# A change to a kernel

A Trainium2 kernel in raw Bass. Each change is traced through the code before it is run; then its result is given, and at the end why.

## The inputs

From the reference program:

~~~python
kernel_name = 'mk_seq_postln_d1_jaxref_r4_3487b8'
~~~

The reference program's inputs, by name, type and shape:

~~~text
L0_attn_x: float32 [8, 512, 256]
L0_attn_c_attn_w: float32 [768, 256]
L0_attn_c_attn_b: float32 [768]
L0_attn_q2l_w: float32 [32, 16]
L0_attn_q2l_b: float32 [32]
L0_attn_kv2l_w: float32 [32, 16]
L0_attn_kv2l_b: float32 [32]
L0_attn_l2o_w: float32 [16, 32]
L0_attn_l2o_b: float32 [16]
L0_attn_wqk_w: float32 [32, 32]
L0_attn_wqk_b: float32 [32]
L0_attn_cproj_w: float32 [256, 256]
L0_attn_cproj_b: float32 [256]
L0_ffn_norm_g: float32 [256]
L0_ffn_norm_b: float32 [256]
L0_ffn_slot_g: float32 [256]
L0_ffn_slot_b: float32 [256]
L0_ffn_scale: float32 [1]
L0_ffn_slot_embeds: float32 [16, 64, 256]
L0_ffn_Wg: float32 [16, 256, 512]
L0_ffn_bg: float32 [16, 512]
L0_ffn_Wu: float32 [16, 256, 512]
L0_ffn_bu: float32 [16, 512]
L0_ffn_Wd: float32 [16, 512, 256]
L0_ffn_bd: float32 [16, 256]
~~~

## The kernel

This version passes the check below. Parts that the changes do not touch are left out, as marked.

~~~python
import concourse.bass as bass
from concourse import mybir
B, T, C = 8, 512, 256
H, HD, L = 16, 16, 32
E, S, F, DO = 16, 64, 512, 256
P = 128
GH = P // L
G = H // GH
NT = T // P
NC = C // P
NS = E * S // P
NF = F // P
# ... lines 13 to 21 left out
QUAD = 4
GROUP_SLOTS = 8
SPAN = G * GROUP_SLOTS
MAX_UNITS = ((0, 0, 4), (1, 0, 4), (2, 0, 2), (2, 2, 2), (3, 0, 2), (3, 2, 2))
EXP_UNITS = ((0, 0, 2), (0, 2, 2), (1, 0, 2), (1, 2, 2), (2, 0, 4), (3, 0, 4))
# ... lines 27 to 31 left out
POOL_AT = {"sin": -27.31, "add": -23.69, "klo": -21.17, "mask": 1.94, "bias": 41.5}
SP_AT = {"xt": -66.0, "x": 31.25, "stack": -19.9, "store": 89.0}
def order(at, front=(), last=(), join=()):
    todo = []
    def add(slot, step):
        todo.append((slot + at[step[0]], len(todo), step))
    for b in range(B):
        for name in at:
            if name in ("lat", "wqk", "neg", "yT", "khi", "qhi", "y", "shuffle", "cos", "qlo", "negmax", "sin", "add", "klo", "stack", "place"):
                for g in range(G):
                    add(SPAN * b + GROUP_SLOTS * g, (name, b, g))
            elif name in ("max", "exp"):
                for g in range(G):
                    for u in range(len(MAX_UNITS)):
                        add(SPAN * b + GROUP_SLOTS * g + UNIT_SLOTS * u, (name, b, g, u))
            elif name in ("pv", "mask"):
                for g in range(G):
                    for j in range(NT):
                        add(SPAN * b + GROUP_SLOTS * g + UNIT_SLOTS * EXP_LAST[j], (name, b, g, j))
            elif name in ("seT", "seh", "sel"):
                for c in range(NC if b == 0 else 0):
                    add(0, (name, b, c))
            elif name not in ("wv", "wlat", "blat", "kvrows", "slotg", "senorm", "sestat", "sescale") or b == 0:
                add(SPAN * b, (name, b))
    attention = [step for _, _, step in sorted(todo)]
    steps, n = [], 0
    for w in range(-2, B):
        for name, ahead, *more in (last if w == B - 1 else front):
            b = ahead if name == "weight" else w + ahead
            if 0 <= b < B:
                left = join[n] if n < len(join) else 0
                while len(attention) > left:
                    steps.append(attention.pop(0))
                steps.append((name, b, *more))
                n += 1
    return steps + attention
def fills(steps):
    free, left = list(range(RING)), [0] * QUAD
    slot_of, turn_of = {}, {}
    last = max(n for n, s in enumerate(steps) if s[0] in MISC_STEPS + ("pv",))
    for n, s in enumerate(steps):
        if n == last:
            free.insert(0, RING)
        if s[0] in PAIR_STEPS:
            r = free.pop(0)
            free.append(r)
# ... lines 78 to 105 stand in the diff
    ALU, ACT, AX = mybir.AluOpType, mybir.ActivationFunctionType, mybir.AxisListType
    pe_steps = order(PE_AT, PE_FRONT, PE_LAST, PE_JOIN)
    slot_of, turn_of, FILLS = fills(pe_steps)
# ... lines 109 to 111 left out
    c2_dram = nc.dram_tensor("c2_dram", (B, P, NS * T), f32).ap()
    sl_dram = nc.dram_tensor("sl_dram", (E, P, NC, B, S), f32).ap()
    KB = 1024
    at = [(nc.sbuf_base + 63) // 64 * 64]
    def place(name, shape, dt, offset=None):
        size = 2 if dt == bf16 else 4
        for n in shape[1:]:
            size *= n
        size = (size + 31) // 32 * 32
        base = at[0] if offset is None else offset
        if offset is None:
            at[0] += size
        assert base + size <= nc.sbuf_usable_end, (name, base + size)
        return nc.alloc_sbuf_tensor_at(name, shape, dt, offset=base)
    ident = place("ident", [P, P], f32)
    rowsum_r = place("rowsum_r", [P, B, NT], f32)
    const_end = at[0]
    ng = place("ng", [P, NC], f32)
    nb_ = place("nb_", [P, NC], f32)
# ... lines 131 to 141 left out
    lat = place("lat", [P, 2, T], f32)
# ... lines 143 to 166 left out
    blat = place("blat", [P, 2, G], f32)
    cpb = place("cpb", [P, C], f32)
    negmax_at = at[0]
    negmax = place("negmax", [P, G, 2, GH, NT], f32)
    zeros = place("zeros", [P, GH, NT], f32)
    mx = place("mx", [P, G, GH, NT], f32)
# ... lines 173 to 177 left out
    sg = place("sg", [P, NC], f32)
    sb_ = place("sb_", [P, NC], f32)
    ss = place("ss", [P, 1], f32)
# ... lines 181 to 189 stand in the diff
    kvr = place("kvr", [L, P], f32)
    l2r = place("l2r", [L, P], f32)
    l2b = place("l2b", [1, P], f32)
# ... lines 193 to 201 left out
    se = place("se", [P, NS, C], f32, temp_at + 18 * KB)
    seT = place("seT", [P, NC, E * S], f32, temp_at + 26 * KB)
    at[0] = attn_at
    z = [place(f"z{i + 1}", [P, NT, C], f32) for i in range(2)]
    zh = [place(f"zh{i}", [P, NT, C], f32r) for i in range(2)]
    zl = [place(f"zl{i}", [P, NT, C], f32r) for i in range(2)]
    xn = place("xn", [P, NC, T], f32)
    xnh = place("xnh", [P, NC, T], f32r)
    xnl = place("xnl", [P, NC, T], f32r)
    s1s, c1, dh, dl = [], [], [], []
# ... lines 212 to 220 left out
    e2 = [place(f"e2{i}", [P, 2, T], f32) for i in range(4)]
# ... lines 222 to 225 left out
    sls = [place(f"sls{i}", [P, NC, 512], f32) for i in range(2)]
# ... lines 227 to 262 left out
    c2 = [place(f"c2{i}", [P, NS, T], f32, raw_at[i]) for i in range(2)]
# ... lines 264 to 270 left out
    ring = [nc.alloc_psum_tensor(f"ring{r}", [P, 2, 512], f32) for r in range(RING)]
    tail = nc.alloc_psum_tensor("tail", [P, 2, 512], f32)
    misc, ybank = tail[:, 0, :], tail[:, 1, :]
    pairs = ring + [tail]
    sem = nc.alloc_semaphore
# ... lines 276 to 280 left out
    pair_filled = [sem(f"pair_filled{r}") for r in range(QUAD)]
    pair_drained = [sem(f"pair_drained{r}") for r in range(QUAD)]
    misc_filled, misc_drained = sem("misc_filled"), sem("misc_drained")
    y_filled, y_drained = sem("y_filled"), sem("y_drained")
# ... lines 285 to 288 left out
    stacked = [sem(f"stacked{g}") for g in range(G)]
    max_placed = [sem(f"max_placed{g}") for g in range(G)]
    neg_ready = sem("neg_ready")
    masked = sem("masked")
    ln_ready, applied = sem("ln_ready"), sem("applied")
    x1_stored, z_stored = sem("x1_stored"), sem("z_stored")
# ... lines 295 to 302 stand in the diff
    bias_loaded = [sem(f"bias_loaded{i}") for i in range(2)]
    w_high, w_low, w_low_pool = sem("w_high"), sem("w_low"), sem("w_low_pool")
    gated, hid_high, hid_low = sem("gated"), sem("hid_high"), sem("hid_low")
    down_filled, down_drained = sem("down_filled"), sem("down_drained")
    eo_placed = [sem(f"eo_placed{i}") for i in range(2)]
    c2_loaded = [[sem(f"c2_loaded{i}_{k}") for k in range(NS // 2)] for i in range(2)]
# ... lines 309 to 313 left out
    def slot(step):
        return slot_of[step]
    def fill_count(step, done=1):
        return turn_of[step] + done
    def misc_count(step, done=1):
        return misc_no[step] + done
    def last_read(engine, g):
        read = ("exp", B - 1, g, len(EXP_UNITS) - 1)
        engine.wait_ge(pair_filled[slot(read)], fill_count(read))
    def group(b, g, done=1):
        return b * G + g + done
    def bcast(ap, shape):
        return ap.to_broadcast(shape)
# ... lines 327 to 344 left out
    def gu_count(p, i, f, done=1):
# ... lines 346 to 352 left out
        nc.tensor.matmul(dst, lh, rh, start=first, stop=False)
        nc.tensor.matmul(dst, ll, rh, start=False, stop=False)
        return nc.tensor.matmul(dst, lh, rl, start=False, stop=last)
    def fp(ap):
        return ap.bitcast(f32)
# ... lines 358 to 365 left out
    with nc.Block() as block:
        @block.sync
        def _(sp):
# ... lines 369 to 389 left out
            def load_weight(p, i, k):
                e = 2 * p + i
                dst, src = (
# ... lines 393 to 402 left out
            for st in order(SP_AT, SP_FRONT, SP_LAST, SP_JOIN):
# ... lines 404 to 413 left out
                elif name == "stack":
                    g, src = st[2], stg[st[2] % 2]
                    sp.wait_ge(misc_drained, misc_count(("wqk", b, g)))
                    sp.wait_ge(k_low, group(b, g))
                    if b:
                        done = ("exp", b - 1, g, len(EXP_UNITS) - 1)
# ... lines 420 to 424 left out
                    )):
                        for h in range(GH):
                            rows = slice(h * L, (h + 1) * L)
# ... lines 428 to 432 left out
                elif name == "z":
                    if b < 2:
                        for read in (("lat", B - 1, G - 1), ("v", B - 1)):
                            sp.wait_ge(pair_filled[slot(read)], fill_count(read))
                        load_z(b)
                    else:
                        sp.wait_ge(pair_filled[slot(("zT", b - 2))], fill_count(("zT", b - 2)))
                        sp.wait_ge(z_low, b - 1)
# ... lines 441 to 447 left out
                elif name == "c2":
                    n = st[2]
                    sp.wait_ge(pair_drained[slot(st)], fill_count(st))
                    sp.dma_start(c2_dram[b, :, 2 * n * T:2 * (n + 1) * T], c2s[n][:, :, :]).then_inc(c2_stored[n], 16)
                elif name == "weight":
                    if st == ("weight", 0, 1):
                        read = ("s1", B - 1, NT - 1)
# ... lines 455 to 462 stand in the diff
                    sp.wait_ge(pair_drained[slot(st)], fill_count(st))
                    for d in range(NC):
                        dst = sl_dram[h * (E // 2):(h + 1) * (E // 2), :, d, b, :].rearrange("e p s -> p e s")
                        sp.dma_start(dst, sls[h][:, d, :].rearrange("p (e s) -> p e s", s=S)).then_inc(sl_stored[h], 16)
# ... lines 467 to 483 left out
            sp.wait_ge(sl_stored[1], B * NC * 16)
# ... lines 485 to 539 left out
        def _(pool):
            nc.gpsimd.memset(ident[:, :], 0.0).then_inc(pool_ready, 1)
# ... lines 542 to 546 left out
            for m in (ident, identb):
# ... lines 548 to 554 left out
            nc.gpsimd.memset(fp(qks[KS_ROWS:KS_ROWS + 2, :, 1, :, :]), 1.0).then_inc(pool_ready, 1)
            pool.wait_ge(pool_ready, POOL_SETUP)
            pool.wait_ge(setup_dve, GBD_DVE)
            g3 = gbd[:, :].rearrange("p (h o) -> p h o", o=HD)
            nc.gpsimd.affine_select(out=g3, in_=g3, compare_op=ALU.is_ge, fill=0.0, base=0,
                                    pattern=[[-HD, P // HD], [0, HD]], channel_multiplier=1).then_inc(gbd_masked, 1)
            pool.wait_ge(gbd_masked, 1)
# ... lines 562 to 568 stand in the diff
                    pool.wait_ge(shuffled, group(b, g))
                    nc.gpsimd.tensor_tensor(out=rot[:, :, :], in0=rot[:, :, :], in1=sin2, op=ALU.mult).then_inc(sined, 1)
                elif name == "add":
                    g = st[2]
                    pool.wait_ge(sined, group(b, g))
                    pool.wait_ge(cosed, group(b, g))
                    nc.gpsimd.tensor_tensor(out=rope[:, :, :], in0=rope[:, :, :], in1=rot[:, :, :], op=ALU.add).then_inc(roped, 1)
                elif name == "klo":
                    g = st[2]
                    pool.wait_ge(k_high, group(b, g))
                    nc.gpsimd.tensor_tensor(out=stg[g % 2][:, 3, :], in0=rope[:, 1, :], in1=fp(stg[g % 2][:, 2, :]),
                                            op=ALU.subtract).then_inc(k_low, 1)
                elif name == "mask":
                    g, j = st[2:]
                    for u, unit in enumerate(EXP_UNITS):
                        if unit[0] == j:
                            done = ("exp", b, g, u)
                            pool.wait_ge(pair_drained[slot(done)], fill_count(done))
                    m = pt[j % 2][:, :, 0:P]
                    nc.gpsimd.affine_select(out=m, in_=m, compare_op=ALU.is_ge, fill=0.0, base=0,
                                            pattern=[[0, GH], [1, P]], channel_multiplier=-1).then_inc(masked, 1)
                elif name == "bias":
                    if b == 0:
                        pool.wait_ge(in_tail, IN_TAIL * 16)
# ... lines 593 to 602 stand in the diff
                nc.gpsimd.tensor_tensor(out=wul[i][:, :, :], in0=wu[i][:, :, :], in1=fp(wuh[i][:, :, :]), op=ALU.subtract).then_inc(w_low_pool, 1)
            def expert(p, i, more):
                if more:
                    split_low(p + i, 1 - i)
                for f in range(NF):
                    n = (2 * p + i) * NF + f
                    pool.wait_ge(hid_high, n + 1)
                    nc.gpsimd.tensor_tensor(out=hl[:, f, :], in0=hid[f % 2][:, :], in1=fp(hh[:, f, :]), op=ALU.subtract).then_inc(hid_low, 1)
# ... lines 611 to 618 left out
        def _(act):
# ... lines 620 to 624 left out
            ):
                act.dma_start(dst, src).then_inc(landed, 16)
# ... lines 627 to 631 left out
            for st in order(ACT_AT, ACT_FRONT, ACT_LAST, ACT_JOIN):
                name, b = st[:2]
                if st in slot_of:
                    tile = pairs[slot(st)]
                    full, empty = pair_filled[slot(st)], pair_drained[slot(st)]
# ... lines 637 to 649 left out
                elif name == "wlat":
                    for w in range(2):
                        act.wait_ge(lat_made, w + 1)
                        for odd in range(2):
                            src = ring[1 + w][:, odd, :].rearrange("p (c m l) -> p c m l", c=NC, m=NC)
# ... lines 655 to 661 left out
                elif name == "seT":
                    c = st[2]
                    act.wait_ge(full, fill_count(st))
                    nc.scalar.activation(seT[:, c, :].rearrange("p (k s) -> p k s", k=2), tile[:, :, :], ACT.Identity,
                                         bias=sb_[:, c:c + 1], scale=sg[:, c:c + 1]).then_inc(empty, 1)
                elif name == "seh":
                    c = st[2]
                    done = ("seT", b, c)
# ... lines 670 to 682 left out
                elif name == "neg":
# ... lines 684 to 687 left out
                    if b:
                        done = ("exp", b - 1, g, len(EXP_UNITS) - 1)
# ... lines 690 to 697 left out
                elif name == "y":
                    g = st[2]
                    act.wait_ge(y_filled, group(b, g))
                    if group(b, g, 0):
                        read = ("yT", b, g - 1) if g else ("yT", b - 1, G - 1)
                        act.wait_ge(misc_filled, misc_count(read))
                    nc.scalar.activation(ys[:, :], ybank[:, :], ACT.Copy).then_inc(y_drained, 1)
                elif name == "yTT":
                    act.wait_ge(full, fill_count(st))
                    if b:
                        read = ("cproj", b - 1)
                        act.wait_ge(pair_filled[slot(read)], fill_count(read))
                    nc.scalar.activation(yT_[:, :, :], tile[:, :, :], ACT.Copy).then_inc(empty, 1)
                elif name == "apply":
                    act.wait_ge(ln_ready, b + 1)
                    act.wait_ge(x1_stored, b * 16)
                    for w, dst in enumerate((x1, x[b % 2])):
                        for t in range(NT):
                            last = nc.scalar.activation(dst[:, t, :], x[b % 2][:, t, :], ACT.Identity, bias=nmean[:, w, t:t + 1], scale=ny[:, w, t:t + 1])
                    last.then_inc(applied, 1)
                elif name == "xn":
                    act.wait_ge(pair_drained[slot(("zT", b))], fill_count(("zT", b)))
                    if b:
                        for t in range(NT):
                            read = ("s1", b - 1, t)
                            act.wait_ge(pair_filled[slot(read)], fill_count(read))
                    nc.scalar.activation(xnh[:, :, :], xn[:, :, :], ACT.Copy).then_inc(xn_high, 1)
                elif name == "zh":
                    act.wait_ge(z_loaded[b % 2], (b // 2 + 1) * 16)
                    if b >= 2:
                        read = ("slots", b - 2, 1)
                        act.wait_ge(pair_filled[slot(read)], fill_count(read))
                    nc.scalar.activation(zh[b % 2][:, :, :], z[b % 2][:, :, :], ACT.Copy).then_inc(z_high, 1)
                elif name == "s1":
                    n = st[2]
                    act.wait_ge(s1_max, b * NT + n + 1)
                    if (b, n) == (0, 0):
                        act.wait_ge(cosed, B * G)
                        act.wait_ge(roped, B * G)
                        act.wait_ge(k_low, B * G)
                        act.wait_ge(misc_filled, misc_count(("wqk", B - 1, G - 1)))
                        for g in range(G):
                            act.wait_ge(stacked[g], B * 3 * GH * 16)
# ... lines 741 to 771 stand in the diff
                    act.wait_ge(c2_stored[n], b * 16)
                    if b == 0 and n < 2:
                        last_read(act, 0)
                    elif b == 0:
                        act.wait_ge(y_filled, B * G)
# ... lines 777 to 782 stand in the diff
                if f == 0:
                    act.wait_ge(bias_loaded[i], (p + 1) * 32)
                nc.scalar.activation(gate[f % 2][:, :], ring[gu_slot(i, f)][:, 0, :], ACT.Gelu, bias=bias_e[i][:, f:f + 1]).then_inc(gated, 1)
            def hid_split(p, i, f):
# ... lines 787 to 789 left out
                nc.scalar.activation(hh[:, f, :], hid[f % 2][:, :], ACT.Copy).then_inc(hid_high, 1)
# ... lines 791 to 829 left out
        def _(dve):
# ... lines 831 to 848 left out
            def blink(ins):
                chain[0] += 1
                ins.then_inc(dve_chain, 1)
                dve.wait_ge(dve_chain, chain[0])
# ... lines 853 to 859 left out
            for st in order(DVE_AT, DVE_FRONT, DVE_LAST, DVE_JOIN):
# ... lines 861 to 924 left out
                elif name == "shuffle":
                    g = st[2]
                    src = ("lat", b, g)
# ... lines 928 to 930 left out
                elif name == "cos":
                    g, src = st[2], ("lat", b, st[2])
                    dve.wait_ge(pair_drained[slot(src)], fill_count(src))
                    dve.wait_ge(k_low, group(b, g, 0))
                    if group(b, g, 0):
                        read = ("wqk", b, g - 1) if g else ("wqk", b - 1, G - 1)
# ... lines 937 to 949 left out
                elif name == "negmax":
                    g = st[2]
                    for r in range(QUAD):
                        done = [fill_count(s) for s in (("max", b, g, u) for u in range(len(MAX_UNITS))) if slot(s) == r]
# ... lines 954 to 959 left out
                elif name == "yT":
                    g = st[2]
                    dve.wait_ge(misc_filled, misc_count(st))
                    if b and g == 0:
                        read = ("yTT", b - 1)
# ... lines 965 to 974 left out
                elif name == "ln":
                    src = ("cproj", b)
                    dve.wait_ge(pair_drained[slot(src)], fill_count(src))
# ... lines 978 to 985 left out
                    blink(nc.vector.tensor_scalar(out=nv[:, 1, :], in0=meanvar[:, 0:NT, 1], scalar1=1.0 + EPS, scalar2=EPS * EPS,
                                                  op0=ALU.mult, op1=ALU.add))
                    rsqrt_of(blink, nv[:, :, :], ny[:, :, :], nt_[:, :, :])
                    nc.vector.scalar_tensor_tensor(out=nmean[:, :, :], in0=bcast(meanvar[:, 0:NT, 0].unsqueeze(1), [P, 2, NT]), scalar=-1.0,
                                                   in1=ny[:, :, :], op0=ALU.mult, op1=ALU.mult).then_inc(ln_ready, 1)
                elif name == "zT":
                    dve.wait_ge(full, fill_count(st))
# ... lines 993 to 995 left out
                    for c in range(NC):
                        last = nc.vector.tensor_scalar(out=xn[:, c, :], in0=tile[:, c, :], scalar1=ng[:, c:c + 1], scalar2=nb_[:, c:c + 1],
                                                       op0=ALU.mult, op1=ALU.add)
                    last.then_inc(empty, 1)
                elif name == "xn":
                    dve.wait_ge(xn_high, b + 1)
                    nc.vector.tensor_tensor(out=xnl[:, :, :], in0=xn[:, :, :], in1=fp(xnh[:, :, :]), op=ALU.subtract).then_inc(xn_low, 1)
                elif name == "s1":
# ... lines 1004 to 1040 stand in the diff
                    dve.wait_ge(sl_stored[h], b * NC * 16)
# ... lines 1042 to 1050 stand in the diff
            assert chain[0] == CHAIN, chain[0]
            def hidden(p, i, f):
                n = (2 * p + i) * NF
                dve.wait_ge(gated, n + f + 1)
                dve.wait_ge(hid_low, n + max(f - 1, 0))
                nc.vector.scalar_tensor_tensor(out=hid[f % 2][:, :], in0=ring[gu_slot(i, f)][:, 1, :], scalar=bias_e[i][:, NF + f:NF + f + 1],
                                               in1=gate[f % 2][:, :], op0=ALU.add, op1=ALU.mult).then_inc(gu_drained[gu_slot(i, f)], 1)
            def drain_down(p, i, tile=tail):
                dve.wait_ge(down_filled, 2 * p + i + 1)
                dve.wait_ge(eo_placed[i], p * 32)
                for m in range(2):
                    last = nc.vector.tensor_tensor(out=est[i][:, 2 * m:2 * m + 2, :], in0=tile[:, m, :].rearrange("p (q o) -> p q o", q=2),
                                                   in1=bcast(bdb[i][:, :].unsqueeze(1), [P, 2, DO]), op=ALU.add)
# ... lines 1064 to 1123 left out
        def _(pe):
            pe.wait_ge(in_lat, IN_LAT * 16)
            nc.tensor.matmul(ring[0][:, 0, 0:P], kvr[:, :], l2r[:, :], start=True, stop=True).then_inc(gbd_made, 1)
            for w in range(2):
                for g in range(G):
                    rows, m = slice(g % 2 * 64, g % 2 * 64 + 64), 2 * w + g // 2
                    for c in range(NC):
                        dst = ring[1 + w][:, g % 2, (c * NC + g // 2) * P:(c * NC + g // 2 + 1) * P]
# ... lines 1132 to 1139 left out
            for st in pe_steps:
# ... lines 1141 to 1245 left out
                elif name == "cproj":
                    src = ("yTT", b)
                    pe.wait_ge(pair_drained[slot(src)], fill_count(src))
# ... lines 1249 to 1254 left out
                    last.then_inc(full, 1)
                elif name == "zT":
                    pe.wait_ge(z_loaded[b % 2], (b // 2 + 1) * 16)
                    for c in range(NC):
                        for t in range(NT):
                            last = nc.tensor.transpose(tile[:, c, t * P:(t + 1) * P], z[b % 2][:, t, c * P:(c + 1) * P], ident[:, :])
                    last.then_inc(full, 1)
                elif name == "s1":
# ... lines 1263 to 1267 left out
                    rows = slice(t * P, (t + 1) * P)
                    for k in range(2):
                        cols = slice(k * 512, (k + 1) * 512)
# ... lines 1271 to 1292 stand in the diff
                    if n == 0:
                        for t in range(NT):
                            src = ("s1", b, t)
                            pe.wait_ge(pair_drained[slot(src)], fill_count(src))
                    for k in range(2):
                        for t in range(NT):
                            last = nc.tensor.transpose(tile[:, k, t * P:(t + 1) * P], c1[b % 2][:, t, (2 * n + k) * P:(2 * n + k + 1) * P], ident[:, :])
# ... lines 1300 to 1308 stand in the diff
                        for t in range(NT):
                            last = mm3(tile[:, d, :], zh[b % 2][:, t, d * P:(d + 1) * P], zl[b % 2][:, t, d * P:(d + 1) * P], dh[h][:, t, :], dl[h][:, t, :],
                                       t == 0, t == NT - 1)
                    last.then_inc(full, 1)
            def gate_up(p, i, f):
                r = gu_slot(i, f)
                pe.wait_ge(gu_drained[r], gu_count(p, i, f, 0))
                if first(p) and i * NF + f < RING:
                    pe.wait_ge(pair_drained[r], FILLS[r])
# ... lines 1318 to 1320 left out
                cols = slice(f * P, (f + 1) * P)
                for k, (wh, wlo) in enumerate(((wgh[i], wgl[i]), (wuh[i], wul[i]))):
                    for c in range(NC):
                        last = mm3(ring[r][:, k, :], wh[:, c, cols], wlo[:, c, cols], slh[i][:, c, :], sll[i][:, c, :], c == 0, c == NC - 1)
                last.then_inc(gu_filled[r], 1)
            def down_step(p, i, tile=tail):
# ... lines 1327 to 1330 left out
                if first(p) and i == 0:
                    pe.wait_ge(pair_drained[RING], FILLS[RING])
                for m in range(B // 2):
                    rows = slice(m * P, (m + 1) * P)
# ... lines 1335 to 1423 left out
~~~

## The check

Each version is built for the chip and then run in the instruction-level simulator with its race detector on. The run must end, and the outputs must be finite and agree with the reference within bounds. A version can fail by a data race, a semaphore race, a deadlock, NaN or inf, wrong values, a read of memory that it has not written, or a refusal by the build. The simulator fills memory that was never written with NaN and refuses most reads of bytes that still belong to an earlier tile. The race detector takes semaphore waits and drains, with what follows from them, as order. Queue order serves between TensorE's matmuls and transposes, except in the row-tile case below; on another engine it does not order a compute instruction's write after an earlier compute instruction's read, whatever the distance. It also counts as data races, when nothing orders them, two engines on one PSUM bank and 32-partition quadrant, reads included; two matmuls from different row tiles of one tiling mode into one bank and quadrant; and two Pool instructions in which different Q7 cores both read or both write the same 16 partitions, the cores being counted from each operand's start partition. A wait on an engine's compute instruction covers its earlier compute instructions. Most reads of SBUF or PSUM bytes last written under another tensor's name are refused, padding included.

## Change 1, to the kernel above

~~~diff
--- before.py
+++ after.py
@@ -78,28 +78,29 @@
             slot_of[s], turn_of[s] = r, left[r]
             left[r] += 1
     return slot_of, turn_of, left
-PE_FRONT = (("zT", 1), ("c2", 0, 0), ("c2", 0, 1), ("s2", 0, 0), ("s2", 0, 1), ("s2", 0, 2), ("slots", -1, 1), ("d", 0, 0),
-            ("s2", 0, 3), ("d", 0, 1), ("s1", 1, 0), ("d", 0, 2), ("s1", 1, 1), ("s1", 1, 2), ("d", 0, 3), ("s1", 1, 3),
-            ("slots", 0, 0), ("c2", 0, 2), ("c2", 0, 3))
-ACT_FRONT = (("c2", 0, 0), ("c2", 0, 1), ("xn", 1), ("s2", 0, 0), ("s2", 0, 1), ("s2", 0, 2), ("zh", 1), ("d", 0, 0), ("d", 0, 1),
-             ("s2", 0, 3), ("d", 0, 2), ("s1", 1, 0), ("s1", 1, 1), ("d", 0, 3), ("s1", 1, 2), ("s1", 1, 3), ("c2", 0, 2), ("c2", 0, 3))
-DVE_FRONT = (("zT", 1), ("s2", 0, 0), ("s2", 0, 1), ("s2", 0, 2), ("e2", 0, 0), ("xn", 1), ("e2", 0, 1), ("e2", 0, 2), ("slots", -1, 1),
-             ("s2", 0, 3), ("d", 0, 0), ("d", 0, 1), ("e2", 0, 3), ("s1", 1, 0), ("d", 0, 2), ("s1", 1, 1), ("s1", 1, 2), ("d", 0, 3),
-             ("s1", 1, 3), ("slots", 0, 0), ("rows", 1))
+PE_FRONT = (("topT", 0), ("zT", 1), ("c2", 0, 0), ("c2", 0, 1), ("topB", 0), ("sumT", -1, 1), ("slots", -1, 1), ("sumB", -1, 1),
+            ("c2", 0, 2), ("c2", 0, 3), ("s1", 1, 0), ("s1", 1, 1), ("s1", 1, 2), ("s1", 1, 3), ("sumT", 0, 0), ("slots", 0, 0), ("sumB", 0, 0))
+ACT_FRONT = (("c2", 0, 0), ("c2", 0, 1), ("xn", 1), ("e", 0, 0), ("e", 0, 1), ("sumB", -1, 1), ("c2", 0, 2), ("c2", 0, 3), ("e", 0, 2),
+             ("s1", 1, 0), ("e", 0, 3), ("s1", 1, 1), ("zh", 1), ("s1", 1, 2), ("s1", 1, 3), ("sumB", 0, 0))
+DVE_FRONT = (("topT", 0), ("zT", 1), ("sub", 0, 0), ("sub", 0, 1), ("xn", 1), ("sub", 0, 2), ("sub", 0, 3), ("sumT", -1, 1),
+             ("slots", -1, 1), ("s1", 1, 0), ("s1", 1, 1), ("s1", 1, 2), ("sumT", 0, 0), ("s1", 1, 3), ("slots", 0, 0), ("rows", 1))
+POOL_FRONT = (("lo", 0, 0), ("lo", 0, 1), ("sum", 0, 0), ("lo", 0, 2), ("lo", 0, 3), ("sum", 0, 1), ("zl", 1))
 SP_FRONT = (("c2", 0, 0), ("c2", 0, 1), ("slots", -1, 1), ("z", 2), ("slots", 0, 0), ("c2", 0, 2), ("c2", 0, 3))
-PE_LAST = (("s2", 0, 0), ("s2", 0, 1), ("s2", 0, 2), ("slots", -1, 1), ("d", 0, 0), ("s2", 0, 3), ("d", 0, 1), ("d", 0, 2), ("slots", 0, 0),
-           ("d", 0, 3), ("c2", 0, 0), ("c2", 0, 1), ("c2", 0, 2), ("c2", 0, 3), ("slots", 0, 1))
-ACT_LAST = (("s2", 0, 0), ("s2", 0, 1), ("s2", 0, 2), ("d", 0, 0), ("s2", 0, 3), ("d", 0, 1), ("d", 0, 2), ("weight", 0, 1), ("d", 0, 3),
-            ("weight", 0, 2), ("weight", 0, 3), ("c2", 0, 0), ("c2", 0, 1), ("c2", 0, 2), ("c2", 0, 3), ("weight", 0, 0))
-DVE_LAST = (("s2", 0, 0), ("s2", 0, 1), ("s2", 0, 2), ("e2", 0, 0), ("e2", 0, 1), ("slots", -1, 1), ("s2", 0, 3), ("d", 0, 0), ("e2", 0, 2),
-            ("d", 0, 1), ("e2", 0, 3), ("d", 0, 2), ("slots", 0, 0), ("d", 0, 3), ("weight", 0, 1), ("weight", 0, 3), ("weight", 0, 0), ("slots", 0, 1))
+PE_LAST = (("topT", 0), ("c2", 0, 0), ("c2", 0, 1), ("topB", 0), ("sumT", -1, 1), ("slots", -1, 1), ("sumB", -1, 1), ("c2", 0, 2), ("c2", 0, 3),
+           ("sumT", 0, 0), ("slots", 0, 0), ("sumB", 0, 0), ("sumT", 0, 1), ("slots", 0, 1), ("sumB", 0, 1))
+ACT_LAST = (("c2", 0, 0), ("c2", 0, 1), ("e", 0, 0), ("e", 0, 1), ("sumB", -1, 1), ("e", 0, 2), ("c2", 0, 2), ("c2", 0, 3), ("e", 0, 3),
+            ("weight", 0, 1), ("sumB", 0, 0), ("weight", 0, 2), ("weight", 0, 3), ("sumB", 0, 1), ("weight", 0, 0))
+DVE_LAST = (("topT", 0), ("sub", 0, 0), ("sub", 0, 1), ("sub", 0, 2), ("sub", 0, 3), ("sumT", -1, 1), ("slots", -1, 1),
+            ("sumT", 0, 0), ("weight", 0, 1), ("slots", 0, 0), ("sumT", 0, 1), ("weight", 0, 3), ("weight", 0, 0), ("slots", 0, 1))
+POOL_LAST = (("lo", 0, 0), ("lo", 0, 1), ("sum", 0, 0), ("lo", 0, 2), ("lo", 0, 3), ("sum", 0, 1))
 SP_LAST = (("weight", 0, 1), ("weight", 0, 2), ("weight", 0, 3), ("slots", -1, 1), ("slots", 0, 0), ("weight", 0, 0), ("weight", 1, 0),
            ("c2", 0, 0), ("c2", 0, 1), ("c2", 0, 2), ("c2", 0, 3), ("slots", 0, 1))
-PE_JOIN = (55, 28, 28, 23, 23, 18, 18, 18, 17, 17, 14, 12, 12, 12, 5, 3, 3, 1, 1)
-ACT_JOIN = (29, 23, 18, 18, 15, 14, 12, 12, 12, 11, 10, 10, 9, 9, 8, 8, 3, 2, 1, 1, 1, 1, 1, 1, 1, 1, 1, 1, 1, 1, 1, 1, 1, 1)
-DVE_JOIN = (21, 16, 9, 8, 6, 6, 5, 5, 5, 5, 5, 5, 5, 5, 5, 5, 5, 4, 4, 3, 3, 2, 2, 2, 1)
-SP_JOIN = (6, 5, 2, 2, 1, 1, 1, 1, 1, 1)
-PAIR_STEPS = ("lat", "max", "exp", "v", "yTT", "cproj", "wv", "seT", "zT", "s1", "s2", "d", "c2", "slots")
+PE_JOIN = ()
+ACT_JOIN = ()
+DVE_JOIN = ()
+SP_JOIN = ()
+POOL_JOIN = ()
+PAIR_STEPS = ("lat", "max", "exp", "v", "yTT", "cproj", "wv", "seT", "zT", "s1", "topT", "topB", "sumT", "sumB", "c2", "slots")
 MISC_STEPS = ("wqk", "neg", "yT")
 def block_kernel(nc, a, out):
     f32, f32r, bf16, i32 = mybir.dt.float32, mybir.dt.float32r, mybir.dt.bfloat16, mybir.dt.int32
@@ -181,9 +182,9 @@
     snv, sny, snt, snm = (place(n, [P, 8], f32) for n in ("snv", "sny", "snt", "snm"))
     m1 = place("m1", [P, 2, NT], f32)
     cs = place("cs", [P, 2, NT], f32)
-    m2 = place("m2", [P, NT, 2], f32)
-    es = place("es", [P, NT, 2], f32)
-    res = place("res", [P, NT, 2], f32)
+    m2 = place("m2", [P, NS], f32)
+    es = place("es", [P, NS], f32)
+    res = place("res", [P, NS], f32)
     at[0] = temp_at
     wn = place("wn", [P, 6, C], f32)
     wl = place("wl", [P, 2, P], f32)
@@ -295,8 +296,8 @@
     dve_chain = sem("dve_chain")
     z_loaded = [sem(f"z_loaded{i}") for i in range(2)]
     z_high, z_low, xn_high, xn_low = sem("z_high"), sem("z_low"), sem("xn_high"), sem("xn_low")
-    s1_max, s2_max, rows_ready = sem("s1_max"), sem("s2_max"), sem("rows_ready")
-    e2_ready, d_high = sem("e2_ready"), sem("d_high")
+    s1_max, rows_ready = sem("s1_max"), sem("rows_ready")
+    topped, shifted, e_made, d_low, summed = (sem(n) for n in ("topped", "shifted", "e_made", "d_low", "summed"))
     c2_stored, sl_stored = [sem(f"c2_stored{k}") for k in range(4)], [sem(f"sl_stored{h}") for h in range(2)]
     waited = sem("waited")
     w_loaded = [[sem(f"w_loaded{i}_{k}") for k in range(4)] for i in range(2)]
@@ -455,8 +456,6 @@
                         sp.wait_ge(pair_filled[slot(read)], fill_count(read))
                     elif st[2] == 0:
                         sp.wait_ge(sl_stored[0], B * NC * 16)
-                        read = ("d", B - 1, 1)
-                        sp.wait_ge(pair_filled[slot(read)], fill_count(read))
                     load_weight(0, b, st[2])
                 elif name == "slots":
                     h = st[2]
@@ -562,7 +561,7 @@
             nc.gpsimd.affine_select(out=g3, in_=g3, compare_op=ALU.is_ge, fill=0.0, base=HD - 1,
                                     pattern=[[HD, P // HD], [0, HD]], channel_multiplier=-1).then_inc(gbd_masked, 1)
             pool.wait_ge(in_rope, IN_ROPE * 16)
-            for st in order(POOL_AT):
+            for st in order(POOL_AT, POOL_FRONT, POOL_LAST, POOL_JOIN):
                 name, b = st[:2]
                 if name == "sin":
                     g = st[2]
@@ -593,10 +592,26 @@
                     pool.wait_ge(x_loaded[b % 2], (b // 2 + 1) * 16)
                     nc.gpsimd.tensor_tensor(out=x[b % 2][:, :, :], in0=x[b % 2][:, :, :],
                                             in1=bcast(cpb[:, :].unsqueeze(1), [P, NT, C]), op=ALU.add).then_inc(x_biased, 1)
-            for b in range(B):
-                pool.wait_ge(z_high, b + 1)
-                nc.gpsimd.tensor_tensor(out=zl[b % 2][:, :, :], in0=z[b % 2][:, :, :], in1=fp(zh[b % 2][:, :, :]),
-                                        op=ALU.subtract).then_inc(z_low, 1)
+                elif name == "lo":
+                    u = st[2]
+                    h, rows = u // 2, slice(u % 2 * 2, u % 2 * 2 + 2)
+                    pool.wait_ge(e_made, 4 * b + u + 1)
+                    if b == 0 and u == 0:
+                        last_read(pool, 2)
+                    elif b == 0 and u == 2:
+                        pool.wait_ge(y_filled, B * G)
+                    nc.gpsimd.tensor_tensor(out=dl[h][:, rows, :], in0=e2[u][:, :, :], in1=fp(dh[h][:, rows, :]), op=ALU.subtract).then_inc(d_low, 1)
+                elif name == "sum":
+                    h = st[2]
+                    n = 4 * b + 2 * h + 2
+                    pool.wait_ge(e_made, n)
+                    nc.gpsimd.tensor_tensor(out=e2[2 * h][:, :, :], in0=e2[2 * h][:, :, :], in1=e2[2 * h + 1][:, :, :], op=ALU.add).then_inc(summed, 1)
+                    pool.wait_ge(summed, n - 1)
+                    nc.gpsimd.tensor_tensor(out=e2[2 * h][:, 0, :], in0=e2[2 * h][:, 0, :], in1=e2[2 * h][:, 1, :], op=ALU.add).then_inc(summed, 1)
+                elif name == "zl":
+                    pool.wait_ge(z_high, b + 1)
+                    nc.gpsimd.tensor_tensor(out=zl[b % 2][:, :, :], in0=z[b % 2][:, :, :], in1=fp(zh[b % 2][:, :, :]),
+                                            op=ALU.subtract).then_inc(z_low, 1)
             def split_low(p, i):
                 n = 2 * p + i
                 pool.wait_ge(w_high, n * 4 + (FIRST_SPLITS.index(2) + 1 if first(p) and i == 0 else 3))
@@ -741,31 +756,38 @@
                     elif (b, n) == (1, 0):
                         last_read(act, G - 1)
                         act.wait_ge(y_filled, B * G)
+                    elif b >= 2 and n == 0:
+                        read = ("topB", b - 2)
+                        act.wait_ge(pair_drained[slot(read)], fill_count(read))
                     nc.scalar.activation(s1s[b % 2][:, n, :].rearrange("p (k s) -> p k s", k=2), tile[:, :, :], ACT.Copy)
+                    if n:
+                        act.wait_ge(topped, 3 * b + n)
                     nc.scalar.activation(c1[b % 2][:, n, :].rearrange("p (k s) -> p k s", k=2), tile[:, :, :], ACT.Exp,
                                          bias=m1[:, b % 2, n:n + 1], accum_out=cs[:, b % 2, n:n + 1]).then_inc(empty, 1)
-                elif name == "s2":
-                    n = st[2]
-                    act.wait_ge(s2_max, b * NT + n + 1)
+                elif name == "e":
+                    u = st[2]
+                    h, rows = u // 2, slice(u % 2 * 2, u % 2 * 2 + 2)
+                    if u < 3:
+                        act.wait_ge(shifted, 3 * b + u + 1)
+                    else:
+                        act.wait_ge(pair_drained[slot(("topB", b))], fill_count(("topB", b)))
+                    if b:
+                        read = ("slots", b - 1, h)
+                        act.wait_ge(pair_filled[slot(read)], fill_count(read))
+                    elif u == 0:
+                        last_read(act, 1)
+                    elif u == 2:
+                        act.wait_ge(y_filled, B * G)
+                    nc.scalar.activation(dh[h][:, rows, :], e2[u][:, :, :], ACT.Exp)
+                    nc.scalar.activation(e2[u][:, :, :], e2[u][:, :, :], ACT.Exp).then_inc(e_made, 1)
+                elif name == "sumB":
+                    h = st[2]
+                    act.wait_ge(full, fill_count(st))
+                    act.wait_ge(sl_stored[h], b * NC * 16)
                     if b == 0:
-                        last_read(act, n // 2)
-                    for k in range(2):
-                        done = nc.scalar.activation(e2[n][:, k, :], tile[:, k, :], ACT.Exp, bias=m2[:, n, k:k + 1],
-                                                    accum_out=es[:, n, k:k + 1])
-                    done.then_inc(empty, 1)
-                elif name == "d":
-                    n = st[2]
-                    act.wait_ge(full, fill_count(st))
-                    if b:
-                        read = ("slots", b - 1, n // 2)
+                        read = ("cproj", B - 1)
                         act.wait_ge(pair_filled[slot(read)], fill_count(read))
-                    elif n < 2:
-                        last_read(act, 1)
-                    else:
-                        act.wait_ge(y_filled, B * G)
-                    dst = dh[n // 2][:, :, n % 2 * 256:n % 2 * 256 + 256].rearrange("p n (k s) -> p k n s", k=2)
-                    for k in range(2):
-                        nc.scalar.activation(dst[:, k], tile[:, k, :].rearrange("p (n s) -> p n s", n=NT), ACT.Copy).then_inc(d_high, 1)
+                    nc.scalar.activation(sls[h][:, 1, :], tile[:, 0, :], ACT.Copy).then_inc(empty, 1)
                 elif name == "c2":
                     n = st[2]
                     act.wait_ge(full, fill_count(st))
@@ -777,6 +799,9 @@
                         act.wait_ge(misc_filled, misc_count(("yT", B - 1, G - 1)))
                     nc.scalar.activation(c2s[n][:, :, :], tile[:, :, :], ACT.Copy).then_inc(empty, 1)
                 elif name == "weight":
+                    if st == ("weight", 0, 1):
+                        read = ("topB", B - 2)
+                        act.wait_ge(pair_drained[slot(read)], fill_count(read))
                     split_high(0, b, st[2])
             def gelu(p, i, f):
                 act.wait_ge(gu_filled[gu_slot(i, f)], gu_count(p, i, f))
@@ -1004,37 +1029,43 @@
                     n = st[2]
                     dve.wait_ge(full, fill_count(st))
                     nc.vector.tensor_reduce(out=m1[:, b % 2, n:n + 1], in_=tile[:, :, :], axis=AX.XY, op=ALU.max, negate=True).then_inc(s1_max, 1)
+                    if n:
+                        most = xn[:, :, :].rearrange("p c t -> p (c t)")
+                        if n == 1:
+                            src = ("s1", b, 0)
+                            dve.wait_ge(pair_drained[slot(src)], fill_count(src))
+                        else:
+                            dve.wait_ge(topped, 3 * b + n - 1)
+                        nc.vector.tensor_tensor(out=most, in0=s1s[b % 2][:, 0, :] if n == 1 else most, in1=tile[:, :, :].rearrange("p k s -> p (k s)"),
+                                                op=ALU.max).then_inc(topped, 1)
                 elif name == "rows":
                     for t in range(NT):
                         done = ("s1", b, t)
                         dve.wait_ge(pair_drained[slot(done)], fill_count(done))
                     nc.vector.reciprocal(rowsum_r[:, b, :], cs[:, b % 2, :]).then_inc(rows_ready, 1)
-                elif name == "s2":
-                    n = st[2]
+                elif name == "topT":
                     dve.wait_ge(full, fill_count(st))
-                    nc.vector.tensor_reduce(out=m2[:, n, :], in_=tile[:, :, :], axis=AX.X, op=ALU.max, negate=True).then_inc(s2_max, 1)
-                elif name == "e2":
-                    n = st[2]
-                    src = ("s2", b, n)
-                    dve.wait_ge(pair_drained[slot(src)], fill_count(src))
-                    blink(nc.vector.reciprocal(res[:, n, :], es[:, n, :]))
-                    for k in range(2):
-                        last = nc.vector.tensor_scalar(out=e2[n][:, k, :], in0=e2[n][:, k, :], scalar1=res[:, n, k:k + 1],
-                                                       scalar2=None, op0=ALU.mult)
-                    last.then_inc(e2_ready, 1)
-                elif name == "d":
-                    n = st[2]
-                    dve.wait_ge(d_high, 2 * (b * NT + n + 1))
-                    if b == 0 and n < 2:
-                        last_read(dve, 2)
-                    elif b == 0:
-                        dve.wait_ge(y_filled, B * G)
-                    cols = slice(n % 2 * 256, n % 2 * 256 + 256)
-                    for k in range(2):
-                        last = nc.vector.tensor_tensor(out=dl[n // 2][:, :, cols].rearrange("p n (k s) -> p k n s", k=2)[:, k],
-                                                       in0=tile[:, k, :].rearrange("p (n s) -> p n s", n=NT),
-                                                       in1=fp(dh[n // 2][:, :, cols]).rearrange("p n (k s) -> p k n s", k=2)[:, k], op=ALU.subtract)
-                    last.then_inc(empty, 1)
+                    nc.vector.tensor_reduce(out=m2[:, :], in_=tile[:, :, :].rearrange("p k (j q) -> p (k j) q", q=P), axis=AX.X, op=ALU.max,
+                                            negate=True).then_inc(empty, 1)
+                elif name == "sub":
+                    u = st[2]
+                    h, rows = u // 2, slice(u % 2 * 2, u % 2 * 2 + 2)
+                    src = ("topB", b)
+                    if u == 0:
+                        dve.wait_ge(pair_filled[slot(src)], fill_count(src))
+                    if b == 0 and u % 2 == 0:
+                        last_read(dve, h)
+                    elif u % 2 == 0:
+                        read = ("sumT", b - 1, h)
+                        dve.wait_ge(pair_filled[slot(read)], fill_count(read))
+                    nc.vector.tensor_tensor(out=e2[u][:, :, :], in0=s1s[b % 2][:, rows, h * 512:(h + 1) * 512],
+                                            in1=bcast(pairs[slot(src)][:, h, :].unsqueeze(1), [P, 2, 512]),
+                                            op=ALU.add).then_inc(shifted if u < 3 else pair_drained[slot(src)], 1)
+                elif name == "sumT":
+                    n = slice(st[2] * 4, st[2] * 4 + 4)
+                    dve.wait_ge(full, fill_count(st))
+                    blink(nc.vector.tensor_reduce(out=es[:, n], in_=tile[:, 0, :].rearrange("p (j q) -> p j q", q=P), axis=AX.X, op=ALU.add))
+                    nc.vector.reciprocal(res[:, n], es[:, n]).then_inc(empty, 1)
                 elif name == "slots":
                     h = st[2]
                     dve.wait_ge(full, fill_count(st))
@@ -1042,9 +1073,13 @@
                     if b == 0:
                         read = ("cproj", B - 1)
                         dve.wait_ge(pair_filled[slot(read)], fill_count(read))
+                    dve.wait_ge(pair_drained[slot(("sumB", b, h))], fill_count(("sumB", b, h)))
                     for d in range(NC):
-                        last = nc.vector.tensor_scalar(out=sls[h][:, d, :], in0=tile[:, d, :], scalar1=ng[:, d:d + 1], scalar2=nb_[:, d:d + 1],
-                                                       op0=ALU.mult, op1=ALU.add)
+                        last = nc.vector.scalar_tensor_tensor(out=sls[h][:, d, :], in0=tile[:, d, :], scalar=ng[:, d:d + 1], in1=sls[h][:, 1, :],
+                                                              op0=ALU.mult, op1=ALU.mult)
+                    blink(last)
+                    for d in range(NC):
+                        last = nc.vector.tensor_scalar(out=sls[h][:, d, :], in0=sls[h][:, d, :], scalar1=nb_[:, d:d + 1], scalar2=None, op0=ALU.add)
                     last.then_inc(empty, 1)
                 elif name == "weight":
                     split_low(0, b, st[2])
@@ -1271,22 +1306,30 @@
                         for c in range(NC):
                             last = mm3(tile[:, k, :], xnh[:, c, rows], xnl[:, c, rows], seh[:, c, cols], sel_[:, c, cols], c == 0, c == NC - 1)
                     last.then_inc(full, 1)
-                elif name == "s2":
-                    n = st[2]
-                    if n == 0:
-                        for t in range(NT):
-                            src = ("s1", b, t)
-                            pe.wait_ge(pair_drained[slot(src)], fill_count(src))
-                    for k in range(2):
-                        for t in range(NT):
-                            last = nc.tensor.transpose(tile[:, k, t * P:(t + 1) * P], s1s[b % 2][:, t, (2 * n + k) * P:(2 * n + k + 1) * P], ident[:, :])
-                    last.then_inc(full, 1)
-                elif name == "d":
-                    n = st[2]
-                    pe.wait_ge(e2_ready, b * NT + n + 1)
-                    for k in range(2):
-                        for t in range(NT):
-                            last = nc.tensor.transpose(tile[:, k, t * P:(t + 1) * P], e2[n][:, k, t * P:(t + 1) * P], ident[:, :])
+                elif name == "topT":
+                    pe.wait_ge(topped, 3 * b + 3)
+                    most = xn[:, :, :].rearrange("p c t -> p (c t)")
+                    for n in range(NS):
+                        last = nc.tensor.transpose(tile[:, n // 4, n % 4 * P:(n % 4 + 1) * P], most[:, n * P:(n + 1) * P], ident[:, :])
+                    last.then_inc(full, 1)
+                elif name == "topB":
+                    src = ("topT", b)
+                    pe.wait_ge(pair_drained[slot(src)], fill_count(src))
+                    for n in range(NS):
+                        last = nc.tensor.transpose(tile[:, n // 4, n % 4 * P:(n % 4 + 1) * P], bcast(m2[:, n:n + 1], [P, P]), ident[:, :])
+                    last.then_inc(full, 1)
+                elif name == "sumT":
+                    h = st[2]
+                    pe.wait_ge(summed, 4 * b + 2 * h + 2)
+                    for j in range(4):
+                        last = nc.tensor.transpose(tile[:, 0, j * P:(j + 1) * P], e2[2 * h][:, 0, j * P:(j + 1) * P], ident[:, :])
+                    last.then_inc(full, 1)
+                elif name == "sumB":
+                    h = st[2]
+                    src = ("sumT", b, h)
+                    pe.wait_ge(pair_drained[slot(src)], fill_count(src))
+                    for j in range(4):
+                        last = nc.tensor.transpose(tile[:, 0, j * P:(j + 1) * P], bcast(res[:, 4 * h + j:4 * h + j + 1], [P, P]), ident[:, :])
                     last.then_inc(full, 1)
                 elif name == "c2":
                     n = st[2]
@@ -1300,9 +1343,7 @@
                     last.then_inc(full, 1)
                 elif name == "slots":
                     h = st[2]
-                    for n in (2 * h, 2 * h + 1):
-                        src = ("d", b, n)
-                        pe.wait_ge(pair_drained[slot(src)], fill_count(src))
+                    pe.wait_ge(d_low, 4 * b + 2 * h + 2)
                     if h == 0:
                         pe.wait_ge(z_low, b + 1)
                     for d in range(NC):
~~~

### Trace

**Step 1. The hunks.**
1. Step lists: `s2`, `d`, `e2` give way to `topT`, `topB`, `sumT`, `sumB`, `e`, `sub`, `lo`, `sum`, `zl`. All `*_JOIN` become empty.
2. `m2`, `es`, `res`: `[P, NT, 2]` becomes `[P, NS]`.
3. New semaphores `topped`, `shifted`, `e_made`, `d_low`, `summed`.
4. SP `weight` loses its wait on `("d", B - 1, 1)`.
5. Pool's `order` call takes the front lists.
6. Pool gains `lo` (writes `dl`), `sum` (in place on `e2`) and `zl`.
7. ACT `s1` gains waits on `topB` and `topped`; new `e` (`dh`, `e2`) and `sumB` (`sls[h][:, 1, :]`).
8. ACT `weight` gains a `topB` wait.
9. DVE `s1` gains a running max into `xn` that reads the PSUM `tile`; new `topT`, `sub`, `sumT`.
10. DVE `slots` is rewritten with a `blink`.
11. PE gains four transpose steps.
12. PE `slots` waits on `d_low`.

**Step 2. Space and asserts.** NT = 4 and NS = 16·64/128 = 8, so each of the three tensors holds 8 floats before and after. Does `assert chain[0] == CHAIN` still hold? The removed `e2` step had 4 blinks per batch, 32 in all. New: `sumT` 2 and `slots` 2 per batch, again 32. The count matches.

**Step 3. Operands.** The max, `sub` and the `scalar_tensor_tensor` each take one PSUM tensor input, which is the limit that the Trainium skill's "PSUM — Partial Sum Buffer" sets for VectorE. In the changed steps Pool touches only SBUF tensors (`e2`, `dh`, `dl`, `z`, `zh`, `zl`). The transposes read SBUF and write fp32 to PSUM, 128 columns within one bank. On a broadcast input such as `bcast(m2[:, n:n + 1], [P, P])` to a transpose, the Trainium skill does not say; this stays open as a small chance of refusal.

**Step 4. Is the first `s1` reached?** With empty joins `left = 0`, so all attention steps come first on each engine. At w = -2 only SP has a step, `("z", 0)`. At w = -1:
- PE: `zT 0`, then `s1 0` for n = 0..3.
- ACT: `xn 0`, `s1 0 0`, `s1 0 1`, `zh 0`, `s1 0 2`, `s1 0 3`.
- DVE: `zT 0`, `xn 0`, `s1 0` for n = 0..3, `rows 0`.

The chain `z_loaded`, PE `zT`, DVE `zT`, `xn_high`, `xn_low` has no cycle. ACT at n = 1 waits `topped >= 1`, which needs DVE's max for n = 1, which needs the drain of `("s1", 0, 0)`, an earlier ACT step. These waits can all be met, so the steps run.

**Step 5. PSUM readers in `s1`.** For (b, n) = (0, 1), DVE runs:
- `tensor_reduce(out=m1..., in_=tile[:, :, :], ...).then_inc(s1_max, 1)`, taking `s1_max` to 2;
- `dve.wait_ge(pair_drained[slot(src)], ...)` for `("s1", 0, 0)`;
- `tensor_tensor(out=most, ..., in1=tile[:, :, :].rearrange(...), op=ALU.max).then_inc(topped, 1)`.

ACT runs:
- `act.wait_ge(s1_max, b * NT + n + 1)`, value 2;
- `activation(s1s[b % 2][:, n, :]..., tile[:, :, :], ACT.Copy)`;
- `if n: act.wait_ge(topped, 3 * b + n)`;
- the `Exp` that reads `tile`.

Is the Copy ordered with DVE's max? The `topped` wait stands after the Copy, so it guards only the Exp. `s1_max >= 2` covers the reduce, which comes before the max. In the other direction, DVE waits for ACT's Exp of n = 0, which comes before the Copy of n = 1, and the Copy itself increments nothing. The extra waits for (0, 0) and (1, 0) do not apply at n = 1.

Both instructions read both banks of the pair on all 128 partitions. The check counts two engines on one bank and quadrant as a race, reads included, and the PSUM page cited above reports the same collision for a ScalarE read against a VectorE read. At (0, 2) DVE waits only on its own `topped >= 1`. At (7, 3) it waits `topped >= 23` while ACT's Copy waits `s1_max >= 32`. Neither links the Copy to the max. This is an unordered bank conflict on 24 steps, first at (0, 1).

**Step 6. `xn` reused as `most`.** Its earlier readers are ACT's `xnh` copy and DVE's `xnl` subtraction. DVE waits on `full`, which follows PE matmuls reading `xnl`; PE's waits for that step are left out. For the next batch, DVE's `zT` writes `xn` after DVE's `topT`, whose wait on `full` covers PE's transposes of `most`. `pe.wait_ge(topped, 3 * b + 3)` is 3 for b = 0 and 24 for b = 7, matching three increments per batch.

**Step 7. Slot cycle in a middle window.** Four pairs rotate. `topB` reuses the slot of `topT`, `sumT` that of `zT`, `slots` that of `c2 0`, `sumB` that of `c2 1`, and `c2 2` that of `topB`, drained by `sub 3`. DVE's `sub 2` needs `("sumT", b - 1, 1)` filled, which PE issues before `c2 2`. DVE's `slots` needs ACT's `sumB`, which follows `e 0` and `e 1`; these need `shifted` values 3b+1 and 3b+2 from earlier DVE steps. This part of the window makes progress.

**Step 8. ACT `e`.** `activation(dh..., e2[u], ACT.Exp)` reads `e2[u]`, and the next line writes `e2[u]` in place with no wait between. Under the check, queue order on ScalarE does not order a write after an earlier read. This is a second race, first at (0, 0) in window 0.

**Step 9. Pool `lo` and `sum`.** `lo` u = 0 reads `e2[0]` and increments `d_low`. `sum` h = 0 writes `e2[0]` after `pool.wait_ge(e_made, 2)` only, and `e_made` comes from ACT. No wait on `d_low` precedes that write, so it is a third race. The counts agree: `summed` wait n - 1 = 1 for (0, 0), PE waits 2; for (7, 1) they are 31 and 32. PE's `d_low` waits run from 2 to 32.

**Step 10. DVE `slots`.** ACT's write of `sls[h][:, 1, :]` is covered by the wait on the drain of `sumB`. For d = 0 the instruction reads `in1=sls[h][:, 1, :]`; for d = 1 it writes `sls[h][:, 1, :]`. The `blink` comes only after both, which leaves a fourth same-engine write after read.

**Step 11. First writers and removed waits.** `m2` is written by DVE `topT` before PE `topB` waits on its drain. `res[:, n]` is written by `sumT` before `sumB` waits likewise. `sumT` and `sumB` write and read only `tile[:, 0, :]`. The placement of the weights, which decides whether SP's removed `d` wait matters, is left out; it concerns the last window only.

**Step 12. Weighing.** The chain count and the space are unchanged, and no printed operand breaks a stated rule. The conflict of step 5 lacks an ordering on every schedule and arises in window -1, before the races of steps 8 to 10 in window 0. All four are of the same kind. The forecast is a data race: ACT's Copy and DVE's max reading the same PSUM pair at `("s1", 0, 1)`.

Verdict before the run: it fails with a data race (chance of passing: 3 in 100).

### Result

The version failed with a data race.

~~~text
PsumBankConflict: PSUM bank conflict (core 0): Activation READ(tail) and the earlier DVE READ(tail) both use PSUM bank 6, partitions 0-31, and nothing orders them: the earlier instruction is DVE instruction #668 and engine Activation is only synchronized with DVE instructions through #667.
Prior Instruction I-5429 : DVE TensorTensor wait:S[pair_drained2]>=148 out=[dt.float32@xn_135_set:[[1024, 128], [1, 1024]]] in=[dt.float32@s1s0_138_set:[[4096, 128], [1, 1024]], dt.float32@tail_set:[[1024, 128], [1, 1024]]] op=AluOpType.max  update:S[topped]++1
Current Instruction I-3271 : ACT Activation wait:S[s1_max]>=2 out=[dt.float32@s1s0_138_set+1024:[[4096, 128], [1, 1024]]] in=[dt.float32@tail_set:[[1024, 128], [1, 1024]], 0, 1, 0] func=ActivationFunctionType.Copy 
Prior Instruction Traceback:
  File 
~~~

## Trying a fix

Step 5 found this fault. DVE #668, the max into `xn`, and ACT's Copy at `s1_max>=2` both read `tail`, bank 6; ACT knows DVE through #667, the reduce. The Copy must follow the max, so the existing `topped` wait has to precede both ACT reads of `tile`.

~~~diff
--- before.py
+++ after.py
@@ -760,7 +760,7 @@
                         read = ("topB", b - 2)
                         act.wait_ge(pair_drained[slot(read)], fill_count(read))
-                    nc.scalar.activation(s1s[b % 2][:, n, :].rearrange("p (k s) -> p k s", k=2), tile[:, :, :], ACT.Copy)
                     if n:
                         act.wait_ge(topped, 3 * b + n)
+                    nc.scalar.activation(s1s[b % 2][:, n, :].rearrange("p (k s) -> p k s", k=2), tile[:, :, :], ACT.Copy)
                     nc.scalar.activation(c1[b % 2][:, n, :].rearrange("p (k s) -> p k s", k=2), tile[:, :, :], ACT.Exp,
                                          bias=m1[:, b % 2, n:n + 1], accum_out=cs[:, b % 2, n:n + 1]).then_inc(empty, 1)
~~~

The max of tile n needs PE's fill of tile n and earlier drains and maxima, never the Copy of tile n, so the moved wait closes no cycle, and all counts stay. The same-engine in-place writes of steps 8 to 10 resemble `apply`, which reads `x[b % 2]` and then rewrites it without a wait in the passing version. They, and the left-out weight placement against the longer life of `xn`, remain the risk; a pass is likelier than not. Chance of passing: 72 in 100.

The patched version passed the check.

The pass confirms that the moved wait closes the bank conflict, and the check reported none of the pairs of steps 8 to 10; the patched version was not run on a chip. The patch cures the fault. It gives up only the overlap of ACT's Copy with DVE's max, which was the fault itself. The try's "The Copy must follow the max" names one of two possible orders: a max that waits for the Copy, with the Exp still after the max, would also separate the reads, but would need an increment that covers the Copy, such as one on the Copy or on an explicit drain after it. For n > 0 the `s1_max` wait is now redundant but harmless. The forecast's weight placement rests on left-out lines.

## Why change 1 failed

The rule is in the check and in the Trainium skill's "PSUM — Partial Sum Buffer" alike: two engines may not use one bank and quadrant at once, reads included. Before the change the reduce was DVE's only read of that tile, so `s1_max` covered it. That page measured such overlapping reads raising `PSUM_COLLISION` and returning wrong data, so on a chip the kernel could end with that error and wrong data.

The trace in hindsight. Step 5 decided it. Steps 8 to 10 called three more pairs races ("a second race", "a third race", "a fourth same-engine write after read"). The patched version keeps those lines unchanged and the check reported none, so only step 5's race counts here. Each of those writes is in place, by an instruction that itself reads the bytes, as in `apply`. Step 12's "All four are of the same kind" falls with them: one was a cross-engine bank conflict. The broadcast transpose that step 3 left open was built and run. Steps 6 and 11 rested partly on left-out lines; the patched version ran those paths unchanged, which settles nothing about the chip.

To carry over. When a change adds a PSUM read on one engine after the instruction that increments the handoff semaphore, check that this read and every access by the other engine to that bank and quadrant, a plain read included, are ordered one way or the other. Where the other engine comes second, as here, its first access has to come after a wait that covers the new last reader.
